# A change to a kernel

A Trainium2 kernel in raw Bass. Each change is traced through the code before it is run; then its result is given, and at the end why.

## The inputs

From the reference program:

~~~python
kernel_name = 'mk_seq_preln_d1_jaxref_r8_f59ed2'
_drawn_inputs = setup_inputs
def setup_inputs(seed: int=0):
    np.random.seed(seed)
    _w = jnp.asarray
    def _L0_attn_setup():
        import jax, jax.numpy as jnp
        import numpy as np
        NUM_HEADS = 16
        def _stablemax3_s(x):
            pos = 1.0 + x * (1.0 + 0.5 * x * (1.0 + x / 3.0))
            neg = 1.0 / (1.0 - x * (1.0 - 0.5 * x * (1.0 - x / 3.0)))
            return jnp.where(x >= 0, pos, neg)
        def stablemax3(logits, axis=-1):
            logits = logits - jnp.max(logits, axis=axis, keepdims=True)
            s = _stablemax3_s(logits)
            return s / jnp.sum(s, axis=axis, keepdims=True)
        key = jax.random.key(seed)
        k1, k2, k3 = jax.random.split(key, 3)
        B, S, D = (2, 256, 128)
        x = jax.random.normal(k1, (B, S, D), dtype=jnp.float32)
        w_qkv = jax.random.normal(k2, (3 * D, D), dtype=jnp.float32) * 0.02
        w_out = jax.random.normal(k3, (D, D), dtype=jnp.float32) * 0.02
        b_out = jnp.zeros((D,), dtype=jnp.float32)
        return {'x': x, 'w_qkv': w_qkv, 'w_out': w_out, 'b_out': b_out}
    _L0_attn_in = _L0_attn_setup()
    def _L0_ffn_setup():
        import jax, jax.numpy as jnp
        import numpy as np
        B, S, D, F, E, K = (4, 256, 128, 512, 4, 2)
        key = jax.random.key(seed)
        k = jax.random.split(key, 6)
        x = jax.random.normal(k[0], (B, S, D), jnp.float32)
        router_w = jax.random.normal(k[1], (D, E), jnp.float32) * D ** (-0.5)
        router_b = jnp.zeros((E,), jnp.float32)
        w1 = jax.random.normal(k[2], (E, D, F), jnp.float32) * 0.02
        w3 = jax.random.normal(k[3], (E, D, F), jnp.float32) * 0.02
        w2 = jax.random.normal(k[4], (E, F, D), jnp.float32) * 0.02
        return {'x': x, 'router_w': router_w, 'router_b': router_b, 'w1': w1, 'w3': w3, 'w2': w2}
    _L0_ffn_in = _L0_ffn_setup()
    _d = {'L0_attn_x': _L0_attn_in['x'], 'L0_attn_w_qkv': _L0_attn_in['w_qkv'], 'L0_attn_w_out': _L0_attn_in['w_out'], 'L0_attn_b_out': _L0_attn_in['b_out'], 'L0_ffn_router_w': _L0_ffn_in['router_w'], 'L0_ffn_router_b': _L0_ffn_in['router_b'], 'L0_ffn_w1': _L0_ffn_in['w1'], 'L0_ffn_w3': _L0_ffn_in['w3'], 'L0_ffn_w2': _L0_ffn_in['w2']}
    _x0 = _d['L0_attn_x']
    _d['L0_attn_x'] = jax.random.normal(jax.random.fold_in(jax.random.key(seed), 1), (32, 256, 128), dtype=_x0.dtype)
    del _x0
    return _d
def setup_inputs(seed=0):
    import zlib
    import numpy as np
    out = dict(_drawn_inputs(seed))
    spreads = {'L0_attn_b_out': (0.0, 0.1), 'L0_ffn_router_b': (0.0, 0.8)}
    factors = {'L0_attn_w_qkv': 8.0,
     'L0_attn_w_out': 8.0,
     'L0_ffn_router_w': 8.0,
     'L0_ffn_w1': 6.373,
     'L0_ffn_w3': 6.343,
     'L0_ffn_w2': 6.352}
    for name, (base, spread) in spreads.items():
        noise = np.random.default_rng([zlib.crc32(name.encode()), seed]).standard_normal(out[name].shape)
        drawn = base * np.exp(spread * noise) if base else spread * noise
        out[name] = jnp.asarray(drawn.astype(out[name].dtype))
    for name, factor in factors.items():
        out[name] = (out[name] * factor).astype(out[name].dtype)
    return out
~~~

## The kernel

This version passes the check below. Parts that the changes do not touch are left out, as marked.

~~~python
import concourse.bass as bass
from concourse import mybir
from contextlib import ExitStack
def attention_then_experts_kernel(nc: bass.Bass, x: bass.AP, w_qkv: bass.AP, w_out: bass.AP, b_out: bass.AP,
                                  router_w: bass.AP, router_b: bass.AP, w1: bass.AP, w3: bass.AP, w2: bass.AP,
                                  out: bass.AP):
    F32 = mybir.dt.float32
    F32R = mybir.dt.float32r
    ALU = mybir.AluOpType
    ACT = mybir.ActivationFunctionType
    AX = mybir.AxisListType
    B, S, D = x.shape
    E, _, F = w1.shape
    H = 16
# ... lines 15 to 17 left out
    C = S // 128
    G = H // 4
    FB = F // 128
    NB = E * FB
    U = G * C
    TILE = 32
    TERMS = 4
    HALF = 32
    MROW = 2 * HALF
    ROWS = MROW + 2
    GP = H // 2
# ... lines 29 to 34 left out
    with ctx:
        def sb(name, shape, dt=F32):
            return ctx.enter_context(nc.sbuf_tensor(name, shape, dt))
        def sem(name):
            return ctx.enter_context(nc.semaphore(name))
        ident = sb("ident", [128, 128])
# ... lines 41 to 49 left out
        earlier = sb("earlier", [128, E, E])
# ... lines 51 to 56 left out
        qk = sb("qk", [128, 2 * S])
        qk_split = sb("qk_split", [128, 2, 2, S], F32R)
        q_tile = sb("q_tile", [128, G, S], F32R)
        k_tile = sb("k_tile", [128, G, S], F32R)
        k_stack = [sb(f"k_stack{i}", [128, GP, S], F32R) for i in range(2)]
        q_pad = [sb(f"q_pad{i}", [128, GP, 2, S], F32R) for i in range(2)]
        v_pad = [sb(f"v_pad{i}", [128, C, H, 48]) for i in range(2)]
        mx = sb("mx", [128, H, C])
        m_split = sb("m_split", [64, 128], F32R)
# ... lines 66 to 77 left out
        mean_var = sb("mean_var", [128, 2 * C, 2])
        eps_all = sb("eps_all", [128, 2 * C])
# ... lines 80 to 83 left out
        ln_var = sb("ln_var", [128, 2 * C])
        rstd0 = sb("rstd0", [128, 2 * C])
# ... lines 86 to 105 left out
        sc = ctx.enter_context(nc.psum_tensor("sc", [128, 2, 4 * S], F32))
        banks = ctx.enter_context(nc.psum_tensor("banks", [128, 3, 2 * S], F32))
        up_b, up_a = banks[:, 0, :], banks[:, 1, :]
        pv = banks[:, 2, :].rearrange("p (a t) -> p a t", a=2)
        spare = banks[:, 1:3, :].rearrange("p a t -> p (a t)")
        router_out = up_b[:, C * D:C * D + C * E].rearrange("p (c e) -> p c e", c=C)
        misc = ctx.enter_context(nc.psum_tensor("misc", [128, 512], F32))
        late_sets = ((up_a, up_b), (sc[:, 0, 0:2 * S], sc[:, 0, 2 * S:4 * S]), (sc[:, 1, 0:2 * S], sc[:, 1, 2 * S:4 * S]))
        late_router = banks[:, 2, C * D:C * D + C * E].rearrange("p (c e) -> p c e", c=C)
        b_bank = [banks[:, 2, :] if u in (3, 5, 7) else up_b for u in range(UP)]
        score_buf = [(sc[:, 0, :], sc[:, 1, :], spare)[u % 3] for u in range(U)]
        def qk_out_of(m):
# ... lines 118 to 125 stand in the diff
        ld_w1 = sem("ld_w1")
        ld_w3 = sem("ld_w3")
        ld_experts = sem("ld_experts")
# ... lines 129 to 131 left out
        blank = [sem(f"blank{i}") for i in range(2)]
# ... lines 133 to 139 left out
        agg_ok = sem("agg_ok")
        var_ok = sem("var_ok")
        lnv_ok = sem("lnv_ok")
        rstd0_ok = sem("rstd0_ok")
        newton_step = sem("newton_step")
        rstd_ok = sem("rstd_ok")
        xn_ok = sem("xn_ok")
        xn2_ok = sem("xn2_ok")
        xnT_full = sem("xnT_full")
# ... lines 149 to 152 left out
        qk_full = sem("qk_full")
        qk_out = sem("qk_out")
        qk_hi_ok = sem("qk_hi_ok")
        qk_ok = sem("qk_ok")
        v_full = sem("v_full")
        v_ok = sem("v_ok")
        qk_stored = sem("qk_stored")
        stacked = [sem(f"stacked{i}") for i in range(2)]
# ... lines 161 to 166 stand in the diff
        first_tiled = [sem(f"first_tiled{i}") for i in range(2)]
        m_stacked = [sem(f"m_stacked{i}") for i in range(2)]
        w_full = sem("w_full")
# ... lines 170 to 206 left out
        STORED = 16 * 3
        TILED = 16 * 2
        FIRST_TILED = 16 * 2 * TERMS
        STACKED = 16 * 3
# ... lines 211 to 214 left out
        def has(i, off):
            return not isinstance(i, int) or 0 <= no(i, off) < B
        def after(eng, s, count):
            if not isinstance(count, int) or count > 0:
                eng.wait_ge(s, count)
# ... lines 220 to 244 left out
        def blank_stacks(eng, par):
            if par == 0:
                eng.wait_ge(xn_ok, 1)
            eng.memset(k_stack[par][:].bitcast(F32), 1.0).then_inc(blank[par], 1)
            eng.memset(q_pad[par][:].bitcast(F32), 0.0).then_inc(blank[par], 1)
        def tile_group(tile, r, g):
            return tile[r::TERMS, g, :].bitcast(F32)
        def group_part(part, g):
            return qk_split[TILE * g:TILE * (g + 1), part % 2, part // 2, :].bitcast(F32)
        def store_queries(eng):
            for k in range(2):
                eng.dma_start(scratch[0][:, 2 * k:2 * k + 2, :],
                              qk_split[:, 0, k, :].unsqueeze(1).to_broadcast([128, 2, S]).bitcast(F32)).then_inc(qk_stored, 16)
        def store_keys(eng):
            both = qk_split[:, 1, :, :].rearrange("p a t -> p (a t)")
            eng.dma_start(scratch[1].rearrange("e (u a) t -> e u (a t)", u=2),
                          both.unsqueeze(1).to_broadcast([128, 2, 2 * S]).bitcast(F32)).then_inc(qk_stored, 16)
        def tile_part(of):
            return scratch[of].rearrange("(g e) r t -> (e r) g t", g=G)
# ... lines 264 to 267 left out
        def load_stack(eng, par):
            eng.dma_start(k_stack[par][0:MROW, :, :].bitcast(F32), stack_part()).then_inc(stacked[par], 16)
        def load_pad(eng, par):
            for j in range(2):
                eng.dma_start(q_pad[par][HALF * j:HALF * (j + 1), :, j, :].bitcast(F32),
                              pad_part(j)).then_inc(stacked[par], 16)
        block = ctx.enter_context(nc.Block())
        @block.sync
        def _(sp):
# ... lines 277 to 293 left out
            def first_half(i, off):
# ... lines 295 to 304 left out
                if has(i, off + 1):
# ... lines 306 to 308 left out
                    if isinstance(i, int) and n == 0:
                        sp.wait_ge(first_tiled[1], TILED)
                    store_keys(sp)
                    if isinstance(i, int) and n == -1:
                        for r, part in enumerate((1, 3, 1, 3)):
                            sp.dma_start(tile_group(k_tile, r, 0), group_part(part, 0)).then_inc(first_tiled[0], 16)
# ... lines 315 to 321 left out
                if has(i, off + 1):
                    sp.wait_ge(qk_stored, stored_qk)
                    after(sp, s_full, scored)
                    if isinstance(i, int) and n == -1:
                        sp.dma_start(k_tile[:, 1:G, :].bitcast(F32), tile_part(1)[:, 1:G, :]).then_inc(first_tiled[1], 16)
                    else:
                        sp.dma_start(k_tile[:].bitcast(F32), tile_part(1)).then_inc(tiled, 16)
                        sp.dma_start(q_tile[:].bitcast(F32), tile_part(0)).then_inc(tiled, 16)
                    after(sp, w_full, w_used)
                    if isinstance(i, int) and 0 <= n + 1 < 2:
                        sp.wait_ge(blank[par], 2)
                    if not (isinstance(i, int) and n == -1):
                        load_stack(sp, par)
                    load_pad(sp, par)
                if isinstance(i, int) and n == 1:
                    sp.dma_start(w2_sb[:], w2.rearrange("e (c p) d -> p (e c) d", p=128)).then_inc(ld_experts, 16)
# ... lines 338 to 343 stand in the diff
                added, out_at = value(n - 1), address((n - 2) * S * D)
                gates_at, gates_read = value(GATE * n), value(16 * (n - 1))
                xn_used, x_from = value(n + 3), address((n + 3) * S * D)
                if has(i, off + 3):
                    sp.wait_ge(xn_ok, xn_used)
# ... lines 349 to 357 stand in the diff
                    sp.dma_start(batch_at(out, out_at), y_acc[par][:]).then_inc(stored[par], 16)
                if has(i, off - 1) and not (isinstance(i, int) and n == B - 1):
                    par = (off - 1) % 2
# ... lines 361 to 372 left out
        def _(pool):
            nc.gpsimd.memset(ident[:], 0.0).then_inc(consts_ok, 1)
# ... lines 375 to 391 left out
            def low_weights(k, lo, hi):
                pool.wait_ge(w_hi_ok, k + 1)
                nc.gpsimd.tensor_tensor(lo[:].rearrange("p e f -> p (e f)"),
                                        hid[:, NB // 2 * k:NB // 2 * (k + 1), :].rearrange("p n t -> p (n t)"),
                                        hi[:].rearrange("p e f -> p (e f)").bitcast(F32),
                                        ALU.subtract).then_inc(split_ok, 1)
            def first_half(i, off):
                if has(i, off + 1) and not (isinstance(i, int) and no(i, off) == -1):
                    m = no(i, off) + 1
                    pool.wait_ge(qk_out, m)
                    after(pool, qk_stored, STORED * m)
                    if isinstance(i, int) and m == 1:
                        pool.wait_ge(first_tiled[0], FIRST_TILED)
                    whole = qk[:].rearrange("p (s t) -> p s t", s=2)
                    nc.gpsimd.tensor_tensor(qk_split[:, :, 0, :], whole, zero[:].unsqueeze(2).to_broadcast([128, 2, S]),
                                            ALU.add).then_inc(qk_hi_ok, 1)
                    pool.wait_ge(qk_hi_ok, m + 1)
                    nc.gpsimd.tensor_tensor(qk_split[:, :, 1, :], whole, qk_split[:, :, 0, :].bitcast(F32),
                                            ALU.subtract).then_inc(qk_ok, 1)
                if isinstance(i, int) and no(i, off) == 0:
                    low_weights(0, w1_lo, w1_hi)
                if isinstance(i, int) and no(i, off) == 1:
                    low_weights(1, w3_lo, w3_hi)
                    pool.wait_ge(proj_ok, 4)
                    nc.gpsimd.tensor_tensor(proj_hi[:].rearrange("p s d -> p (s d)"),
                                            proj_T[:, 0:2, :].rearrange("p s d -> p (s d)"),
                                            zero[:].to_broadcast([128, 2 * D]), ALU.add).then_inc(proj_split_ok, 1)
                    pool.wait_ge(proj_split_ok, 1)
                    nc.gpsimd.tensor_tensor(proj_lo[:].rearrange("p s d -> p (s d)"),
                                            proj_T[:, 0:2, :].rearrange("p s d -> p (s d)"),
                                            proj_hi[:].rearrange("p s d -> p (s d)").bitcast(F32),
                                            ALU.subtract).then_inc(proj_split_ok, 1)
# ... lines 424 to 428 left out
            def second_half(i, off):
                lo, hi = (0 if has(i, off - 1) else C), (2 * C if has(i, off + 2) else C)
                if lo < hi:
# ... lines 432 to 436 left out
                    pool.wait_ge(agg_ok, k + 1)
                    nc.gpsimd.tensor_tensor(var_eps[:, s], mean_var[:, s, 1], eps_all[:, s], ALU.add).then_inc(var_ok, 1)
# ... lines 439 to 441 left out
                    pool.wait_ge(rstd0_ok, k + 1)
                    nc.gpsimd.tensor_tensor(newton[:, s], rstd0[:, s], rstd0[:, s], ALU.mult).then_inc(newton_step, 1)
# ... lines 444 to 453 left out
                    nc.gpsimd.tensor_tensor(rstd[:, s], rstd0[:, s], newton[:, s], ALU.mult).then_inc(rstd_ok, 1)
# ... lines 455 to 466 left out
                if has(i, off - 1):
# ... lines 468 to 470 left out
                    nc.gpsimd.tensor_tensor(xn2_hi[:], xn2_T[:], zero[:].to_broadcast([128, S]),
                                            ALU.add).then_inc(xn2_hi_ok, 1)
                    pool.wait_ge(xn2_hi_ok, m + 1)
                    nc.gpsimd.tensor_tensor(xn2_lo[:], xn2_T[:], xn2_hi[:].bitcast(F32),
                                            ALU.subtract).then_inc(xn2_lo_ok, 1)
                    if settled(no(i, off)) and has(i, off + 2):
# ... lines 477 to 479 left out
                        nc.gpsimd.tensor_tensor(xn_split[:, 0, :], xn_T[:], zero[:].to_broadcast([128, S]),
                                                ALU.add).then_inc(xn_hi_ok, 1)
                        pool.wait_ge(xn_hi_ok, n - 1)
                        nc.gpsimd.tensor_tensor(xn_split[:, 1, :], xn_T[:], xn_split[:, 0, :].bitcast(F32),
                                                ALU.subtract).then_inc(xn_lo_ok, 1)
# ... lines 485 to 488 left out
                    nc.gpsimd.tensor_tensor(above[:].rearrange("p c i j -> p (c i j)"),
                                            above[:].rearrange("p c i j -> p (c i j)"),
                                            equal[:].rearrange("p c i j -> p (c i j)"),
                                            ALU.add).then_inc(rank_step, 1)
                    j, step = E // 2, 2
                    while j:
                        pool.wait_ge(rank_step, RANK * m + step)
                        dst = above[:, :, :, 0:j] if j > 1 else rank[:].unsqueeze(3)
                        nc.gpsimd.tensor_tensor(dst, above[:, :, :, 0:j], above[:, :, :, j:2 * j],
                                                ALU.add).then_inc(rank_step, 1)
# ... lines 499 to 501 left out
                if has(i, off):
# ... lines 503 to 505 left out
                    nc.gpsimd.tensor_tensor(x_resb[:], x_res[:], b_out_all[:].unsqueeze(1).to_broadcast([128, C, D]),
                                            ALU.add).then_inc(xres_ok, 1)
            def drain():
                m, k, s = B - 1, B + 2, slice(0, C)
                pool.wait_ge(agg_ok, k + 1)
                nc.gpsimd.tensor_tensor(var_eps[:, s], mean_var[:, s, 1], eps_all[:, s], ALU.add).then_inc(var_ok, 1)
                pool.wait_ge(var_ok, k + 1)
                nc.gpsimd.tensor_tensor(half_var[:, s], var_eps[:, s], minus_half[:, s], ALU.mult).then_inc(newton_step, 1)
                pool.wait_ge(rstd0_ok, k + 1)
                nc.gpsimd.tensor_tensor(newton[:, s], rstd0[:, s], rstd0[:, s], ALU.mult).then_inc(newton_step, 1)
# ... lines 516 to 518 left out
                nc.gpsimd.tensor_tensor(newton[:, s], newton[:, s], three_halves[:, s], ALU.add).then_inc(newton_step, 1)
                pool.wait_ge(newton_step, 4 * k + 4)
                nc.gpsimd.tensor_tensor(rstd[:, s], rstd0[:, s], newton[:, s], ALU.mult).then_inc(rstd_ok, 1)
# ... lines 522 to 526 left out
                nc.gpsimd.tensor_tensor(above[:].rearrange("p c i j -> p (c i j)"),
                                        above[:].rearrange("p c i j -> p (c i j)"),
                                        equal[:].rearrange("p c i j -> p (c i j)"), ALU.add).then_inc(rank_step, 1)
                j, step = E // 2, 2
                while j:
                    pool.wait_ge(rank_step, RANK * m + step)
                    dst = above[:, :, :, 0:j] if j > 1 else rank[:].unsqueeze(3)
                    nc.gpsimd.tensor_tensor(dst, above[:, :, :, 0:j], above[:, :, :, j:2 * j],
                                            ALU.add).then_inc(rank_step, 1)
                    j, step = j // 2, step + 1
            over_batches(pool, first_half, second_half)
# ... lines 538 to 543 stand in the diff
                    act.preload_act_table_set("silu_and_others")
                def square(u):
                    if not has(i, off):
                        return
                    k = U * n + u
# ... lines 549 to 552 left out
                def silu(u):
                    if not has(i, off - 2):
                        return
                    k = UP * (n - 2) + u
# ... lines 557 to 572 stand in the diff
                        act.wait_ge(consts_v, 3 + 2 * par)
                    act.wait_ge(v_full, m + 1)
# ... lines 575 to 580 stand in the diff
                    nc.scalar.copy(o_T[:], pv).then_inc(o_ok, 1)
                def attention_T_copied():
                    m = n - 1
                    act.wait_ge(attnT_full, m + 1)
                    after(act, res_full, m)
                    nc.scalar.copy(attn_T[:], misc[:, 0:S]).then_inc(attnT_ok, 1)
# ... lines 587 to 589 left out
                if settled(n):
                    if has(i, off + 1):
                        values_copied()
                    silu(1)
                    values_T_copied()
                    square(2)
                    silu(2)
                    square(3)
                    silu(3)
                    square(4)
                    silu(4)
                    square(5)
                    silu(5)
                    square(6)
                    attention_T_copied()
                    silu(6)
                    square(7)
                    silu(7)
                    return
                if early:
# ... lines 610 to 616 stand in the diff
                silu(1)
                if not early:
                    square(2)
                silu(2)
                if not early:
                    square(3)
                silu(3)
                if not early:
                    square(4)
                silu(4)
# ... lines 627 to 631 left out
                silu(5)
# ... lines 633 to 637 left out
            def second_half(i, off):
# ... lines 639 to 641 left out
                def high_weights(k, hi):
                    nc.scalar.copy(hi[:].rearrange("p e f -> p (e f)"),
                                   hid[:, NB // 2 * k:NB // 2 * (k + 1), :].rearrange("p n t -> p (n t)")
                                   ).then_inc(w_hi_ok, 1)
                def log_of(g):
                    act.wait_ge(poly_ok, U * n + C * (g + 1))
                    nc.scalar.activation(poly[:, C * g:C * (g + 1), :], poly[:, C * g:C * (g + 1), :], ACT.Ln,
                                         bias=2.0).then_inc(ln_ok, 1)
                def weights_of(g):
                    act.wait_ge(ln_ok, G * n + g + 1)
                    nc.scalar.activation(poly[:, C * g:C * (g + 1), :], poly[:, C * g:C * (g + 1), :], ACT.Exp,
                                         scale=-1.0).then_inc(p_ok, 1)
                if has(i, off):
                    log_of(0)
# ... lines 656 to 669 stand in the diff
                    nc.scalar.dma_start(hid[:, NB // 2:NB, :].rearrange("p (e k) t -> p e (k t)", e=E),
                                        w3.rearrange("e d f -> d e f")).then_inc(ld_w3, 16)
                if isinstance(i, int) and n == -1:
                    act.wait_ge(ld_w1, 16)
# ... lines 674 to 679 stand in the diff
                    log_of(2)
                    weights_of(0)
                    weights_of(1)
# ... lines 683 to 685 left out
                for g in range(G):
                    if settled(n):
                        break
                    if has(i, off) and g < G - 1:
# ... lines 690 to 692 left out
                if has(i, off - 1):
# ... lines 694 to 696 left out
                    nc.scalar.activation(exp_l[:], shifted[:], ACT.Exp).then_inc(exp_ok, 1)
            def drain():
                def silu(m, u):
                    k = UP * m + u
                    act.wait_ge(a_full, k + 1)
                    after(act, hid_ok, k - 1 if u > 1 else k - u)
                    nc.scalar.activation(silu_a[:, u % 2, :], late_set(m, u)[0], ACT.Silu).then_inc(silu_ok, 1)
                m, k, s = B - 1, B + 2, slice(0, C)
                act.preload_act_table_set("silu_and_others")
                act.wait_ge(pv_full, G * B)
                act.wait_ge(oq_full, B - 1)
                nc.scalar.copy(o_T[:], pv).then_inc(o_ok, 1)
# ... lines 709 to 712 left out
                nc.scalar.copy(attn_T[:], misc[:, 0:S]).then_inc(attnT_ok, 1)
# ... lines 714 to 717 left out
                nc.scalar.activation(ln_var[:, s], var_eps[:, s], ACT.Ln).then_inc(lnv_ok, 1)
                act.wait_ge(lnv_ok, k + 1)
                act.wait_ge(rstd_ok, k)
                nc.scalar.activation(rstd0[:, s], ln_var[:, s], ACT.Exp, scale=-0.5).then_inc(rstd0_ok, 1)
# ... lines 722 to 729 left out
                nc.scalar.activation(exp_l[:], shifted[:], ACT.Exp).then_inc(exp_ok, 1)
# ... lines 731 to 735 left out
        def _(dve):
# ... lines 737 to 751 left out
            def attention_added(i, off):
# ... lines 753 to 757 left out
                nc.vector.tensor_tensor(y_acc[par][:].rearrange("p c d -> p (c d)"), misc[:, 0:C * D],
                                        x_resb[:].rearrange("p c d -> p (c d)"), ALU.add).then_inc(y_ok, C)
# ... lines 760 to 825 left out
            def second_half(i, off):
                n = no(i, off)
                def router_T():
# ... lines 829 to 832 left out
                    nc.vector.tensor_copy(xn2_T[:], misc[:, 0:S]).then_inc(xn2_out, 1)
                lo, hi = (0 if has(i, off - 1) else C), (2 * C if has(i, off + 2) else C)
# ... lines 835 to 841 left out
                def means():
# ... lines 843 to 845 left out
                    last.then_inc(agg_ok, 1)
# ... lines 847 to 850 left out
                def scores_max(u):
                    dve.wait_ge(s_full, U * (n + 1) + u + 1)
                    by_row = mx[:].rearrange("p (g j) c -> p j c g", j=2)
                    nc.vector.tensor_reduce(by_row[:, :, :, u], score_buf[u].rearrange("p (j c t) -> p j c t", j=2, c=C),
                                            AX.X, ALU.min, negate=True).then_inc(s_used, 1)
                def queries_and_keys_copied():
                    m = n + 2
                    dve.wait_ge(qk_full, m + 1)
                    if isinstance(i, int) and m == 0:
# ... lines 860 to 862 left out
                        nc.vector.tensor_tensor(qk_split[:, :, 1, :], whole, qk_split[:, :, 0, :].bitcast(F32),
                                                ALU.subtract).then_inc(qk_ok, 1)
                        return
                    after(dve, qk_ok, m)
                    nc.vector.tensor_copy(qk[:], qk_out_of(m)).then_inc(qk_out, 1)
                def queries_T():
# ... lines 869 to 871 left out
                    nc.vector.tensor_copy(xn_T[:], misc[:, S:2 * S]).then_inc(xnT_ok, 1)
                def experts_added():
                    m, par = n - 2, off % 2
                    dve.wait_ge(down_full, m + 1)
                    nc.vector.tensor_tensor(y_acc[par][:], up_b[:, 0:C * D].rearrange("p (c d) -> p c d", c=C), y_acc[par][:], ALU.add).then_inc(acc_ok, 1)
                def biased_logits():
# ... lines 878 to 880 left out
                    nc.vector.tensor_tensor(logits[:], router_out, router_b_all[:].unsqueeze(1).to_broadcast([128, C, E]),
                                            ALU.add).then_inc(lg_ok, 1)
                def shifted_logits():
# ... lines 884 to 888 left out
                    nc.vector.tensor_tensor(shifted[:], logits[:], top_l[:].unsqueeze(2).to_broadcast([128, C, E]),
                                            ALU.subtract).then_inc(shift_ok, 1)
                def maxima_out():
# ... lines 892 to 901 stand in the diff
                    nc.vector.tensor_tensor(above[:], l_j, l_i, ALU.is_gt)
                    nc.vector.tensor_tensor(equal[:], l_j, l_i, ALU.is_equal).then_inc(compared, 1)
                def gate_step(k):
# ... lines 905 to 909 left out
                    if k == 1:
                        dve.wait_ge(gates_ok, GATE * m + 1)
                        op = nc.vector.tensor_reduce(chosen_sum[:], chosen[:], AX.X, ALU.add)
# ... lines 913 to 951 left out
                if isinstance(i, int) and n == -2:
                    projections()
                    dve.wait_ge(rstd_ok, 1)
                    for c in range(C):
                        last = nc.vector.tensor_scalar(xn[:, c, :], x_in[:, c, :], mean_var[:, C + c, 0:1],
                                                       rstd[:, C + c:C + c + 1], ALU.subtract, ALU.mult)
# ... lines 958 to 964 left out
                for u in range(U):
                    if u == 6 and has(i, off - 1):
# ... lines 967 to 972 stand in the diff
                    maxima_out()
                if has(i, off - 1):
                    biased_logits()
                    shifted_logits()
                if has(i, off + 2) and not (isinstance(i, int) and n == -1):
# ... lines 978 to 984 stand in the diff
                        gate_step(k)
                if has(i, off + 3):
                    input_statistics(n + 3)
            def drain():
# ... lines 989 to 998 left out
                def normalized():
                    by_head = misc[:].rearrange("p (a j b e) -> p a j b e", a=C * G // 2, j=4, e=16)
                    dve.wait_ge(oq_full, B)
                    nc.vector.reciprocal(den_r[:], misc[:].rearrange("p (h e) -> p h e", e=16)[:, :, HD]).then_inc(den_ok, 1)
# ... lines 1003 to 1011 left out
                def attention_added():
# ... lines 1013 to 1015 left out
                    for c in range(C):
                        nc.vector.tensor_tensor(y_acc[par][:, c, :], misc[:, c * D:(c + 1) * D],
                                                x_resb[:, c, :], ALU.add).then_inc(y_ok, 1)
                def statistics():
# ... lines 1020 to 1026 left out
                    last.then_inc(agg_ok, 1)
                def normalized_sum():
                    dve.wait_ge(rstd_ok, k + 1)
                    dve.wait_ge(agg_ok, k + 1)
# ... lines 1031 to 1035 left out
                def up_operand():
                    dve.wait_ge(xn2T_full, B)
                    nc.vector.tensor_copy(q_tile[:, 0, :], misc[:, 0:S]).then_inc(xn2_hi_ok, 1)
                    dve.wait_ge(xn2_hi_ok, B)
                    nc.vector.tensor_tensor(q_tile[:, 1, :], misc[:, 0:S], q_tile[:, 0, :].bitcast(F32),
                                            ALU.subtract).then_inc(xn2_lo_ok, 1)
                    dve.wait_ge(xn2_lo_ok, m)
                    dve.wait_ge(lg_full, m)
                    nc.vector.tensor_copy(xn2_T[:], misc[:, 0:S]).then_inc(xn2_out, 1)
                def router():
# ... lines 1046 to 1054 left out
                    nc.vector.tensor_tensor(shifted[:], logits[:], top_l[:].unsqueeze(2).to_broadcast([128, C, E]),
                                            ALU.subtract).then_inc(shift_ok, 1)
# ... lines 1057 to 1062 left out
                def chosen_gates():
# ... lines 1064 to 1067 left out
                    nc.vector.tensor_reduce(chosen_sum[:], chosen[:], AX.X, ALU.add).then_inc(gates_ok, 1)
# ... lines 1069 to 1115 left out
        def _(pe):
# ... lines 1117 to 1122 left out
            def spare_products(dst, count):
                for _ in range(count):
                    nc.tensor.matmul(dst[:, 0:128], ident[:], ident[:], start=True, stop=True)
# ... lines 1126 to 1130 left out
            def weighted_values(i, off, g):
                n, par = no(i, off), off % 2
                pe.wait_ge(p_ok, G * n + g + 1)
                if g == 0:
                    pe.wait_ge(v_ok, n + 1)
# ... lines 1136 to 1138 left out
                    if has(i, off + 1):
                        pe.wait_ge(s_used, U * (n + 1) + 6)
# ... lines 1141 to 1173 left out
            def late_operand(m):
                return (xn2_hi[:], xn2_lo[:]) if m == LATE else (q_tile[:, 0, :], q_tile[:, 1, :])
            def late_up_a(m, u):
                if m == LATE and u < 3:
                    pe.wait_ge(poly_ok, U * B)
# ... lines 1179 to 1183 left out
            def late_up_b(m, u):
                if m > LATE or u > 2:
                    pe.wait_ge(hid_ok, late_used(m, u))
# ... lines 1187 to 1197 stand in the diff
                    pe.wait_ge(poly_ok, U * m + u - 1)
                dst = distance_buf(m, u)
                for c in range(C):
                    last = nc.tensor.matmul(dst[:, 2 * c * S:2 * (c + 1) * S], k_stack[par][0:ROWS, u, c * 128:(c + 1) * 128],
                                            q_pad[par][0:ROWS, u, :, :].rearrange("p j t -> p (j t)"), start=True, stop=True)
                last.then_inc(w_full, 1)
            def output_projection(i, off):
# ... lines 1205 to 1207 left out
                for c in range(C):
                    last = nc.tensor.matmul(misc[:, c * D:(c + 1) * D], attn_T[:, c * 128:(c + 1) * 128],
                                            proj_T[:, 3, :], start=True, stop=True)
                last.then_inc(res_full, 1)
            def first_half(i, off):
# ... lines 1213 to 1217 left out
                def distance(u):
                    if has(i, off):
                        distances(i, off, u)
                def values():
                    if not has(i, off + 1):
                        return
                    m = n + 1
                    if isinstance(i, int) and m == 0:
# ... lines 1226 to 1231 stand in the diff
                    last.then_inc(v_full, 1)
                def spares(count):
                    if isinstance(i, int) and 0 <= n <= 1:
                        spare_products(up_b if n == 0 else banks[:, 2, :], count)
                def values_T():
# ... lines 1237 to 1240 left out
                    if has(i, off + 1):
                        pe.wait_ge(v_ok, n + 2)
                    else:
                        pe.wait_ge(xn2_out, m)
                        if has(i, off):
                            pe.wait_ge(m_ok, n + 1)
# ... lines 1247 to 1259 left out
                if settled(n):
# ... lines 1261 to 1267 left out
                    distance(3)
# ... lines 1269 to 1272 left out
                    distance(4)
                    up_a_unit(i, off - 2, 4)
                    distance(5)
                    up_b_unit(i, off - 2, 4)
                    up_a_unit(i, off - 2, 5)
                    distance(6)
                    attention_T()
                    up_a_unit(i, off - 2, 6)
                    distance(7)
                    up_b_unit(i, off - 2, 5)
# ... lines 1283 to 1288 stand in the diff
                values()
                if isinstance(i, int) and n == 1:
                    distance(2)
                    weighted_values(i, off - 1, 1)
                    distance(3)
                    weighted_values(i, off - 1, 2)
                    distance(4)
                    weighted_values(i, off - 1, 3)
                    distance(5)
                    values_T()
                    distance(6)
                    spares(2)
                    distance(7)
                    attention_T()
                    spares(2)
# ... lines 1304 to 1334 left out
            def second_half(i, off):
# ... lines 1336 to 1339 left out
                def scores(g):
                    m, par = n + 1, (off + 1) % 2
                    if isinstance(i, int) and m == 0:
                        pe.wait_ge(first_tiled[min(g, 1)], (FIRST_TILED, TILED)[min(g, 1)])
# ... lines 1344 to 1346 left out
                    else:
# ... lines 1348 to 1351 left out
                        pe.wait_ge(s_used, U * m + 2 * g - 1)
# ... lines 1353 to 1386 left out
                def queries_operand():
                    m = n + 2
                    pe.wait_ge(xn_ok, m + 1)
                    after(pe, v_ok, m)
                    if has(i, off - 1):
                        pe.wait_ge(xn2_out, n)
                    for c in range(C):
                        last = nc.tensor.transpose(misc[:, S + c * 128:S + (c + 1) * 128], xn[:, c, :], ident[:])
                    last.then_inc(xnT_full, 1)
                def router_logits():
                    m = n - 1
                    pe.wait_ge(xn2_out, m + 1)
                    after(pe, acc_ok, m)
                    for c in range(C):
# ... lines 1401 to 1408 stand in the diff
                        pe.wait_ge(xnT_ok, n + 3)
                    for part in range(2):
                        last = nc.tensor.matmul(misc[32 * part:32 * (part + 1), 0:128],
                                                   mx[:].rearrange("p h c -> p (h c)"), ident[:], start=True, stop=True)
                    last.then_inc(mT_full, 1)
                def queries_and_keys():
                    m = n + 2
                    pe.wait_ge(xnT_ok, m + 1)
                    if has(i, off + 1) and not (isinstance(i, int) and m == 1):
                        pe.wait_ge(m_ok, n + 2)
                    dst = qk_out_of(m)
                    if settled(n):
                        if isinstance(i, int) and n == 2:
                            pe.wait_ge(proj_split_ok, 2)
                        pe.wait_ge(xn_lo_ok, n - 1)
                        for s in range(2):
                            last = exact(dst[:, s * S:(s + 1) * S], (proj_hi[:, s, :], proj_lo[:, s, :]),
                                         (xn_split[:, 0, :], xn_split[:, 1, :]))
                        last.then_inc(qk_full, 1)
                        return
                    nc.tensor.matmul(dst[:, 0:S], proj_T[:, 0, :], xn_T[:], start=True, stop=True)
                    nc.tensor.matmul(dst[:, S:2 * S], proj_T[:, 1, :], xn_T[:], start=True,
                                     stop=True).then_inc(qk_full, 1)
# ... lines 1432 to 1468 left out
                if filling:
                    spare_products(up_b, 4)
# ... lines 1471 to 1474 left out
                if filling:
                    spare_products(up_b, 4)
# ... lines 1477 to 1479 left out
                if filling:
                    spare_products(up_b, 4)
                down(1, 1)
# ... lines 1483 to 1496 stand in the diff
                    spare_products(up_b, 3)
                    queries_and_keys()
# ... lines 1499 to 1502 left out
                if has(i, off + 2) and not (isinstance(i, int) and n <= 0):
                    queries_operand()
                if has(i, off + 1) and not (isinstance(i, int) and -1 <= n <= 0):
# ... lines 1506 to 1513 stand in the diff
                    up_b_unit(i, off - 1, 0)
                if has(i, off + 2) and not (isinstance(i, int) and -1 <= n <= 0):
                    queries_and_keys()
# ... lines 1517 to 1608 left out
~~~

## The check

Each version is built for the chip and then run in the instruction-level simulator with its race detector on. The run must end, and the outputs must be finite and agree with the reference within bounds. A version can fail by a data race, a semaphore race, a deadlock, NaN or inf, wrong values, a read of memory that it has not written, or a refusal by the build. The simulator fills memory that was never written with NaN and refuses most reads of bytes that still belong to an earlier tile. The race detector takes semaphore waits and drains, with what follows from them, as order. Queue order serves between TensorE's matmuls and transposes, except in the row-tile case below; on another engine it does not order a compute instruction's write after an earlier compute instruction's read, whatever the distance. It also counts as data races, when nothing orders them, two engines on one PSUM bank and 32-partition quadrant, reads included; two matmuls from different row tiles of one tiling mode into one bank and quadrant; and two Pool instructions in which different Q7 cores both read or both write the same 16 partitions, the cores being counted from each operand's start partition. A wait on an engine's compute instruction covers its earlier compute instructions. Most reads of SBUF or PSUM bytes last written under another tensor's name are refused, padding included.

## Change 1, to the kernel above

~~~diff
--- before.py
+++ after.py
@@ -118,8 +118,10 @@
             return up_b if isinstance(m, int) and m == 1 else misc[:]
         low = banks[:, 0:2, :].rearrange("p a t -> p (a t)")
         def distance_buf(m, u):
-            if isinstance(m, int) and 0 <= m < 2:
-                return (sc[:, 0, :], sc[:, 1, :], (spare, low)[m])[u % 3]
+            if isinstance(m, int) and m == 0:
+                return (spare, sc[:, 0, :], sc[:, 1, :])[u % 3]
+            if isinstance(m, int) and m == 1:
+                return (sc[:, 0, :], sc[:, 1, :], low)[u % 3]
             return sc[:, u % 2, :]
         ld_proj = sem("ld_proj")
         ld_bias = sem("ld_bias")
@@ -161,6 +163,11 @@
         s_full = sem("s_full")
         s_used = sem("s_used")
         mT_full = sem("mT_full")
+        mT_early = sem("mT_early")
+        mx_early_hi = sem("mx_early_hi")
+        m_early_ok = sem("m_early_ok")
+        m_early = sem("m_early")
+        m_late = sem("m_late")
         mx_hi_ok = sem("mx_hi_ok")
         m_ok = sem("m_ok")
         tiled = sem("tiled")
@@ -338,6 +345,9 @@
                 if has(i, off):
                     after(sp, xres_ok, res_used)
                     sp.dma_start(x_res[:], batch_at(x, y_from)).then_inc(xr_loaded, 16)
+            def maxima_rows(part, half):
+                return sp.dma_start(q_pad[0][MROW + part:MROW + part + 1, half * GP // 2:(half + 1) * GP // 2, :, :].bitcast(F32),
+                                    m_split[32 * part + H * half:32 * part + H * (half + 1), :].bitcast(F32))
             def second_half(i, off):
                 n = no(i, off)
                 m_split_at = value(n + 2)
@@ -349,9 +359,17 @@
                     sp.dma_start(x_in[:], batch_at(x, x_from)).then_inc(x_loaded, 16)
                 if has(i, off + 1):
                     par = (off + 1) % 2
+                    if isinstance(i, int) and n == -1:
+                        sp.wait_ge(m_early_ok, 1)
+                        maxima_rows(0, 0).then_inc(m_early, 16)
+                        maxima_rows(1, 0).then_inc(m_early, 16)
                     sp.wait_ge(m_ok, m_split_at)
-                    sp.dma_start(q_pad[par][MROW:ROWS, :, :, :].bitcast(F32),
-                                 m_split[:].bitcast(F32)).then_inc(m_stacked[par], 16)
+                    if isinstance(i, int) and n == -1:
+                        maxima_rows(0, 1).then_inc(m_late, 16)
+                        maxima_rows(1, 1).then_inc(m_stacked[0], 16)
+                    else:
+                        sp.dma_start(q_pad[par][MROW:ROWS, :, :, :].bitcast(F32),
+                                     m_split[:].bitcast(F32)).then_inc(m_stacked[par], 16)
                 if has(i, off - 2):
                     par = off % 2
                     sp.wait_ge(acc_ok, added)
@@ -538,6 +556,12 @@
             drain()
         @block.scalar
         def _(act):
+            def input_variance(k, s):
+                act.wait_ge(agg_ok, k + 1)
+                nc.scalar.activation(ln_var[:, s], mean_var[:, s, 1], ACT.Ln, bias=eps_all[:, 0:1]).then_inc(lnv_ok, 1)
+                act.wait_ge(lnv_ok, k + 1)
+                after(act, rstd_ok, k)
+                nc.scalar.activation(rstd0[:, s], ln_var[:, s], ACT.Exp, scale=-0.5).then_inc(rstd0_ok, 1)
             def first_half(i, off):
                 n = no(i, off)
                 if has(i, off - 2):
@@ -557,16 +581,6 @@
                     act.wait_ge(a_full, k + 1)
                     after(act, hid_ok, k - 1 if u > 1 else k - u)
                     nc.scalar.activation(silu_a[:, u % 2, :], up_a[:], ACT.Silu).then_inc(silu_ok, 1)
-                silu(0)
-                if isinstance(i, int) and n == -1:
-                    act.wait_ge(qk_ok, 1)
-                    store_queries(nc.scalar)
-                    for r, part in enumerate((0, 0, 2, 2)):
-                        nc.scalar.dma_start(tile_group(q_tile, r, 0), group_part(part, 0)).then_inc(first_tiled[0], 16)
-                    act.wait_ge(qk_stored, STORED)
-                    nc.scalar.dma_start(q_tile[:, 1:G, :].bitcast(F32), tile_part(0)[:, 1:G, :]).then_inc(first_tiled[1], 16)
-                    act.wait_ge(blank[0], 1)
-                    load_stack(nc.scalar, 0)
                 def values_copied():
                     m, par = n + 1, (off + 1) % 2
                     if isinstance(i, int) and m < 2:
@@ -575,6 +589,18 @@
                     after(act, pv_full, G * (m - 1))
                     nc.scalar.copy(v_pad[par][:, :, :, 16:16 + HD],
                                    misc[:, 0:C * D].rearrange("p (c h d) -> p c h d", c=C, d=HD)).then_inc(v_ok, 1)
+                silu(0)
+                if isinstance(i, int) and n == -1:
+                    act.wait_ge(qk_ok, 1)
+                    store_queries(nc.scalar)
+                    for r, part in enumerate((0, 0, 2, 2)):
+                        nc.scalar.dma_start(tile_group(q_tile, r, 0), group_part(part, 0)).then_inc(first_tiled[0], 16)
+                    input_variance(1, slice(C, 2 * C))
+                    values_copied()
+                    act.wait_ge(qk_stored, STORED)
+                    nc.scalar.dma_start(q_tile[:, 1:G, :].bitcast(F32), tile_part(0)[:, 1:G, :]).then_inc(first_tiled[1], 16)
+                    act.wait_ge(blank[0], 1)
+                    load_stack(nc.scalar, 0)
                 def values_T_copied():
                     act.wait_ge(pv_full, G * n)
                     after(act, oq_full, n - 1)
@@ -610,7 +636,7 @@
                     square(2)
                     square(3)
                     square(4)
-                if has(i, off + 1):
+                if has(i, off + 1) and not (isinstance(i, int) and n == -1):
                     values_copied()
                 if has(i, off - 1):
                     values_T_copied()
@@ -656,14 +682,8 @@
                 if settled(n):
                     log_of(1)
                 lo, hi = (0 if has(i, off - 1) else C), (2 * C if has(i, off + 2) else C)
-                if lo < hi:
-                    k = n + 2
-                    s = slice(lo, hi)
-                    act.wait_ge(agg_ok, k + 1)
-                    nc.scalar.activation(ln_var[:, s], mean_var[:, s, 1], ACT.Ln, bias=eps_all[:, 0:1]).then_inc(lnv_ok, 1)
-                    act.wait_ge(lnv_ok, k + 1)
-                    after(act, rstd_ok, k)
-                    nc.scalar.activation(rstd0[:, s], ln_var[:, s], ACT.Exp, scale=-0.5).then_inc(rstd0_ok, 1)
+                if lo < hi and not (isinstance(i, int) and n == -1):
+                    input_variance(n + 2, slice(lo, hi))
                 if isinstance(i, int) and n == -2:
                     nc.scalar.dma_start(hid[:, 0:NB // 2, :].rearrange("p (e k) t -> p e (k t)", e=E),
                                         w1.rearrange("e d f -> d e f")).then_inc(ld_w1, 16)
@@ -674,6 +694,8 @@
                     high_weights(0, w1_hi)
                     act.wait_ge(xnT_full, 2)
                     nc.scalar.copy(xn_T[:], misc[:, S:2 * S]).then_inc(xnT_ok, 1)
+                    act.wait_ge(qk_full, 2)
+                    nc.scalar.copy(qk[:], qk_out_of(1)).then_inc(qk_out, 1)
                     act.wait_ge(ld_w3, 16)
                     high_weights(1, w3_hi)
                 if settled(n):
@@ -892,10 +914,22 @@
                     m = n + 1
                     dve.wait_ge(mT_full, m + 1)
                     after(dve, m_stacked[off % 2], pair_count(i, off, 16))
+                    if isinstance(i, int) and m == 0:
+                        dve.wait_ge(m_early, 32)
                     nc.vector.tensor_scalar(m_split[:], misc[0:64, 0:128], 1.0, None, ALU.add).then_inc(mx_hi_ok, 1)
                     dve.wait_ge(mx_hi_ok, m + 1)
                     nc.vector.scalar_tensor_tensor(m_split[32:64, :], misc[32:64, 0:128], 1.0,
                                                    m_split[32:64, :].bitcast(F32), ALU.add, ALU.subtract).then_inc(m_ok, 1)
+                def early_maxima_out():
+                    dve.wait_ge(mT_early, 1)
+                    for part in range(2):
+                        last = nc.vector.tensor_scalar(m_split[32 * part:32 * part + H, :], misc[32 * part:32 * part + H, 0:128],
+                                                       1.0, None, ALU.add)
+                    last.then_inc(mx_early_hi, 1)
+                    dve.wait_ge(mx_early_hi, 1)
+                    nc.vector.scalar_tensor_tensor(m_split[32:32 + H, :], misc[32:32 + H, 0:128], 1.0,
+                                                   m_split[32:32 + H, :].bitcast(F32),
+                                                   ALU.add, ALU.subtract).then_inc(m_early_ok, 1)
                 def compare():
                     l_j = logits[:].unsqueeze(2).to_broadcast([128, C, E, E])
                     l_i = logits[:].unsqueeze(3).to_broadcast([128, C, E, E])
@@ -967,6 +1001,8 @@
                         router_T()
                     if has(i, off + 1):
                         scores_max(u)
+                    if u == 4 and isinstance(i, int) and n == -1:
+                        early_maxima_out()
                 if has(i, off - 2):
                     experts_added()
                 if has(i, off + 1):
@@ -978,7 +1014,7 @@
                     queries_T()
                 if has(i, off - 1):
                     compare()
-                if has(i, off + 2):
+                if has(i, off + 2) and not (isinstance(i, int) and n == -1):
                     queries_and_keys_copied()
                 if has(i, off - 1):
                     for k in range(GATE):
@@ -1187,11 +1223,20 @@
                 up(u, late_set(m, u)[1], w3_hi, w3_lo, b_full, late_operand(m))
             def distances(i, off, u):
                 m, par = no(i, off), off % 2
-                if u == 0:
+                if isinstance(i, int) and m == 0:
+                    if u == 0:
+                        pe.wait_ge(stacked[0], STACKED)
+                        pe.wait_ge(m_early, 32)
+                    if u < 3:
+                        pe.wait_ge(s_used, U - 2 + u)
+                    if u == 4:
+                        pe.wait_ge(m_late, 16)
+                        pe.wait_ge(m_stacked[0], 16)
+                elif u == 0:
                     pe.wait_ge(s_used, U * (m + 1))
                     pe.wait_ge(stacked[par], pair_count(i, off, STACKED))
                     pe.wait_ge(m_stacked[par], pair_count(i, off, 16))
-                elif isinstance(i, int) and m < 2:
+                if isinstance(i, int) and m < 2:
                     if u > 2:
                         pe.wait_ge(poly_ok, U * m + u - 2)
                 elif u > 1:
@@ -1226,6 +1271,8 @@
                         pe.wait_ge(qk_ok, 1)
                     else:
                         pe.wait_ge(qk_out, m)
+                    if isinstance(i, int) and m == 1:
+                        pe.wait_ge(m_ok, 1)
                     for c in range(C):
                         last = nc.tensor.matmul(misc[:, c * D:(c + 1) * D], xn_T[:, c * 128:(c + 1) * 128],
                                                 proj_T[:, 2, :], start=True, stop=True)
@@ -1283,6 +1330,15 @@
                     up_a_unit(i, off - 2, 7)
                     up_b_unit(i, off - 2, 6)
                     up_b_unit(i, off - 2, 7)
+                    return
+                if isinstance(i, int) and n == 0:
+                    distance(1)
+                    distance(2)
+                    values()
+                    for u in range(3, U):
+                        distance(u)
+                        spares(2)
+                    spares(8)
                     return
                 distance(0)
                 distance(1)
@@ -1401,8 +1457,18 @@
                         cs = slice(c * 128, (c + 1) * 128)
                         last = nc.tensor.matmul(router_out[:, c, :], xn2_T[:, cs], rw[:], start=True, stop=True)
                     last.then_inc(lg_full, 1)
+                def early_maxima_T():
+                    pe.wait_ge(s_used, U // 2)
+                    pe.wait_ge(v_ok, 1)
+                    for part in range(2):
+                        last = nc.tensor.matmul(misc[32 * part:32 * part + H, 0:128],
+                                                mx[:, 0:H // 2, :].rearrange("p h c -> p (h c)"), ident[:],
+                                                start=True, stop=True)
+                    last.then_inc(mT_early, 1)
                 def maxima_T():
                     pe.wait_ge(s_used, U * (n + 2))
+                    if isinstance(i, int) and n == -1:
+                        pe.wait_ge(m_early_ok, 1)
                     if has(i, off - 1):
                         pe.wait_ge(xn2_out, n)
                     if settled(n) and has(i, off + 2) or isinstance(i, int) and n == -1:
@@ -1483,14 +1549,19 @@
                 if has(i, off - 1):
                     router_operand()
                 down(1, 2)
+                if isinstance(i, int) and n == -1:
+                    early_maxima_T()
+                    queries_operand()
+                    spare_products(up_b, 3)
                 score(3)
-                if isinstance(i, int) and n <= 0:
+                if isinstance(i, int) and n in (-2, 0):
                     queries_operand()
                 down(1, 3)
                 if isinstance(i, int) and n == -1:
-                    spare_products(up_b, 3)
+                    queries_and_keys()
+                    spare_products(misc[:, S:2 * S], 8)
+                    distances(0, 0, 0)
                     maxima_T()
-                    queries_and_keys()
                 if isinstance(i, int) and n == 0:
                     spare_products(up_b, 12)
                     maxima_T()
@@ -1506,8 +1577,6 @@
                     maxima_T()
                 if has(i, off - 1):
                     router_logits()
-                if isinstance(i, int) and n == -1:
-                    spare_products(up_a, 14)
                 if has(i, off - 1):
                     up_a_unit(i, off - 1, 0)
                 if has(i, off - 1):
~~~

### Trace

1. Hunks in order.
 - `distance_buf`: batch 0 rotates `spare`, `sc[0]`, `sc[1]`; batch 1 is unchanged.
 - New semaphores `mT_early`, `mx_early_hi`, `m_early_ok`, `m_early`, `m_late`.
 - SP: `maxima_rows` moves half rows of `m_split` into `q_pad[0]`.
 - ACT: `input_variance` helper; at n = -1 it and `values_copied` move into `first_half`.
 - ACT: the copy `qk` from `qk_out_of(1)` moves here from DVE.
 - DVE: `early_maxima_out` after unit 4; `maxima_out` waits `m_early` 32.
 - PE `distances`: new waits for m = 0. `values`: wait `m_ok` 1 for m = 1. `first_half` at n = 0 has its own list.
 - PE `second_half` at n = -1: `early_maxima_T`, then `queries_operand`, spares, `score(3)`, `queries_and_keys`, spares into `misc`, `distances(0, 0, 0)`, `maxima_T`. The 14 spares into `up_a` go.

2. Distance buffers, batch 0. U = 4·2 = 8. Scores use `(sc0, sc1, spare)[u % 3]`: `spare` is last read by unit 5, `sc0` by unit 6, `sc1` by unit 7. Distance 0 writes `spare` after `s_used` >= 8-2+0 = 6; distance 1 writes `sc0` after 7; distance 2 writes `sc1` after 8. Each count is that of the last reader. Distance 3 returns to `spare` with `poly_ok` >= 1, distance 7 to `sc0` with `poly_ok` >= 5, which covers distance 4. Do these waits match the order? Yes.

3. Early rows. `by_row` is `p j c g`, so unit u fills heads 2u and 2u+1; four units fill heads 0 to 7. `early_maxima_T` waits `s_used` >= U // 2 = 4 and reads `mx[:, 0:8, :]`, 16 columns. DVE units 4 onward write heads 8 and up, other bytes. The product has 16 rows at partitions 0 and 32, legal column positions.

4. DMAs. One row of `q_pad`, half the GP = 8 planes, is 4·2·256 = 2048 elements; 16 rows of `m_split` hold 16·128 = 2048. `m_early` receives 16 + 16, and PE and DVE wait for 32, the full count. The late half raises `m_late` 16 and `m_stacked[0]` 16; distance 4 waits for both. Distances 0 to 3 read planes 0 to 3 only. `maxima_out` rewrites all of `m_split` after `m_early` 32. Nothing is missing here.

5. Stack loads. `stacked[0]` gets one increment of 16 from `load_stack(nc.scalar, 0)` and two from `load_pad`: 48 = STACKED. Distance 0 waits for that before reading `k_stack[0]` and `q_pad[0]`.

6. ACT order at n = -1. `values_copied` needs `v_full` 1, which PE gives in its `first_half`. Then `early_maxima_T` waits `v_ok` 1, so the ACT read of `misc[:, 0:C * D]` ends before PE writes there. The later copy of `qk` waits `qk_full` 2 and reads `up_b`; DVE skips its own copy by the new guard, so `qk_out` keeps one increment for m = 1.

7. The `misc` bank at n = -1. `misc` is `[128, 512]` F32, 2 KiB per partition, exactly one bank. Its accesses now run thus on PE: `early_maxima_T` writes partitions 0-15 and 32-47, `last.then_inc(mT_early, 1)`. PE goes on to `queries_operand`, which transposes into `misc[:, S + c * 128:...]`, all 128 partitions, the same bank, all four quadrants. Its waits with n = -1, m = 1: `pe.wait_ge(xn_ok, 2)`, `after(pe, v_ok, 1)`; the `has(i, off - 1)` wait is off since batch -2 does not exist.

8. DVE meanwhile: after `scores_max(4)` it runs `dve.wait_ge(mT_early, 1)` and reads `misc[32 * part:32 * part + H, 0:128]` in two `tensor_scalar`s, then again in `scalar_tensor_tensor`, and only that raises `m_early_ok`. Columns differ from the transposes' 256 to 511, but bank and quadrants 0 and 1 are the same. The Trainium skill's PSUM page says two engines in one bank and quadrant collide even at disjoint columns.

9. Is there an order by another path? `v_ok` 1 comes from ACT before `mT_early`, so it cannot cover the DVE read. `xn_ok` 2 marks normalized batch 1; its producer lines are left out. The printed DVE loop holds only `router_T`, `scores_max(u)` and `early_maxima_out`, and the printed tail after it holds no write of `xn`, so on DVE it would stand before the loop, ahead of the read. On Pool or elsewhere, the chain is `agg_ok`, `lnv_ok`, `rstd0_ok`, `rstd_ok`, none of which comes from the early maxima. `m_early_ok` is waited on by PE only in `maxima_T`, further down the queue, and by SP. `score(3)` and `distances` come after the transposes too.

10. The same gap continues: ACT's `xn_T` copy waits only `xnT_full` 2 and reads the `misc` bank, with DVE's early read unordered against it. `spare_products(misc[:, S:2 * S], 8)` follows `queries_and_keys`, which waits `xnT_ok` 2 and so covers ACT's read; `has(i, off + 1) and not m == 1` leaves out an `m_ok` wait. Nothing there covers the DVE read either.

11. Remaining places. `maxima_T` waits `m_early_ok` 1 and `xnT_ok` 2, so it is safe after both readers. `values` for m = 1 waits `m_ok` 1, which covers `maxima_out`'s reads of `misc`. No wait cycle appears: `early_maxima_out` needs `s_used` 4 only, before unit 5; `maxima_out` needs `m_early` 32, which SP gives after `m_early_ok`.

12. Weighing: data, counts and buffer rotation hold. The unordered pair, PE transposes of `queries_operand` against DVE's `early_maxima_out` in bank `misc`, quadrants 0 and 1, exists on every schedule, save for an unseen dependence of `xn_ok` 2. The forecast is a PSUM bank conflict reported as a data race.

Verdict before the run: it fails with a data race (chance of passing: 12 in 100).

### Result

The version failed with a data race.

~~~text
PsumBankConflict: PSUM bank conflict (core 0): DVE READ(misc) and the earlier PE WRITE(misc) both use PSUM bank 7, partitions 0-31, and nothing orders them: the earlier instruction is PE instruction #61 and engine DVE is only synchronized with PE instructions through #59.
Prior Instruction I-3625 :  PE Matmult out=[dt.float32@misc_set+384:[[512, 128], [1, 128]]] in=[dt.float32@ident_set:[[128, 128], [1, 128]], dt.float32@xn_set+128:[[256, 128], [1, 128]]] start_tensor_calc=True stop_tensor_calc=True is_transpose=True tile_size=(128, 128) tile_position=(0, 0)  update:S[xnT_full]++1
Current Instruction I-2161 : DVE TensorScalarPtr wait:S[mT_early]>=1 out=[dt.float32r@m_split_set:[[128, 16], [1, 128]]] in=[dt.float32@misc_set:[[512, 16], [1, 128]], 1] op0=AluOpType.add reverse0=False op1=AluOpType.bypass reverse1=False apply_transpose=False is_tensor_scalar_addr=False is_scalar_tensor_tensor=False is_tensor_tensor_scan=False negate_second_output=False 
~~~

## Trying a fix

Steps 7 and 8 found it: PE #61 is the second `queries_operand` transpose, writing `misc` column 384 onward; DVE's `mT_early` wait reaches only #59. The transposes need `m_early_ok` 1, whose `scalar_tensor_tensor` is the last early read; step 10's later accesses then follow.

~~~diff
--- before.py
+++ after.py
@@ -1552,4 +1552,5 @@
                 if isinstance(i, int) and n == -1:
                     early_maxima_T()
+                    pe.wait_ge(m_early_ok, 1)
                     queries_operand()
                     spare_products(up_b, 3)
~~~

`m_early_ok` 1 follows all three early DVE reads, so the transposes, ACT's `xn_T` copy and the spares in `misc` come after them. The new risk is a deadlock: DVE first needs unit 4, and `score(2)` likely stands above `early_maxima_T`, since only `score(3)` follows it. A second fault behind left-out lines, around the early distance 0 or ACT's `qk` copy, is the larger doubt. Chance of passing: 83 in 100.

The patched version passed the check.

The run confirms that one `m_early_ok` wait lets the version pass; it was not run on a chip. The patch cures the fault with an order that is needed, since `queries_operand` fills the same bank, and keeps every hunk. It gives up the overlap of DVE's early reads with the transposes and `score(3)`. The `m_early_ok` wait in `maxima_T` is now redundant. The place of `score(2)` stands in left-out lines and was only inferred.

## Why change 1 failed

Two engines may not use one PSUM bank and 32-partition quadrant without an order, whatever the columns. The rule is the check's own and stands in the Trainium skill's PSUM page.

Before the change, DVE read batch 0's maxima from `misc` only in `maxima_out`, after `maxima_T`. The transposes for batch 1 stood ahead of `maxima_T` in the queue, so no such read could meet them.

A run on a chip would go wrong if the accesses overlap: that page gives `PSUM_COLLISION`, and mostly wrong data for the reader.

The trace in hindsight. Steps 7 and 8 decided it. Step 1 is false where it says that `values_copied` moves into `first_half`: it stood there already, and at n = -1 it only moves further up. Step 11 is false where it says that `early_maxima_out` needs `s_used` 4 only: it waits for `mT_early`, and `early_maxima_T` also waits for `v_ok` 1. Step 9 rested on the left-out producer of `xn_ok`; the message settles that doubt, since no path orders DVE's read with the transpose. Step 10's further pairs, ACT's `xn_T` copy and the spare products in `misc` against the same DVE read, were reported by no run. In the patched version both come after the new wait, by way of `xnT_full` and TensorE's queue. The buffer rotation and the `m_early` count of 32 in steps 2 to 5 fit the pass of the patched version, which keeps those lines. That pass also shows that the added wait closes no wait cycle.

To carry over. When a change adds an early PSUM product with a reader on another engine, list the accesses of every other engine to that bank and quadrant, reads included, at any column, and find the waits that order each of them with that reader.
